# A change to a kernel

A Trainium2 kernel in raw Bass. Each change is traced through the code before it is run; then its result is given, and at the end why.

## The inputs

The reference program's inputs, by name, type and shape:

~~~text
x: float32 [4, 512, 256]
ctx_1024: float32 [4, 512, 256]
itok_BxS2_4_31999: int32 [4, 512]
ctxb_2048x64: float32 [4, 512, 64]
mask_1xS2_bf0: bool [1, 512]
L0_xattn_m_norm_w: float32 [256]
L0_xattn_in_proj_w: float32 [256, 1288]
L0_xattn_conv_w: float32 [768, 4]
L0_xattn_conv_b: float32 [768]
L0_xattn_dt_bias: float32 [8]
L0_xattn_A_log: float32 [8]
L0_xattn_D_skip: float32 [8]
L0_xattn_gnorm_w: float32 [512]
L0_xattn_out_proj_w: float32 [512, 256]
L0_xattn_ca_ln_w: float32 [256]
L0_xattn_ca_ln_b: float32 [256]
L0_xattn_Wq: float32 [256, 256]
L0_xattn_Wk: float32 [256, 256]
L0_xattn_Wv: float32 [256, 256]
L0_xattn_Wo: float32 [256, 256]
L1_xattn_W_q: float32 [256, 128]
L1_xattn_W_k: float32 [256, 128]
L1_xattn_W_v: float32 [256, 128]
L1_xattn_W_o: float32 [128, 256]
L1_xattn_w1: float32 [256, 256]
L1_xattn_b1: float32 [256]
L1_xattn_w2: float32 [256, 256]
L1_xattn_b2: float32 [256]
L2_xattn_q_norm_g: float32 [256]
L2_xattn_q_norm_b: float32 [256]
L2_xattn_kv_norm_g: float32 [256]
L2_xattn_kv_norm_b: float32 [256]
L2_xattn_Wq: float32 [256, 256]
L2_xattn_Wk: float32 [256, 256]
L2_xattn_Wv: float32 [256, 256]
L2_xattn_Wo: float32 [256, 256]
L2_xattn_bo: float32 [256]
L3_xattn_A: float32 [64, 64]
L3_xattn_Bmat: float32 [256, 64]
L3_xattn_Cmat: float32 [64, 256]
L3_xattn_W_in: float32 [256, 256]
L3_xattn_b_in: float32 [256]
L3_xattn_W_qkv: float32 [768, 256]
L3_xattn_b_qkv: float32 [768]
L3_xattn_W_o: float32 [256, 256]
L3_xattn_b_o: float32 [256]
L3_xattn_W_prog: float32 [256, 64]
L3_xattn_b_prog: float32 [256]
L3_xattn_g1: float32 [256]
L3_xattn_beta1: float32 [256]
L3_xattn_g2: float32 [256]
L3_xattn_beta2: float32 [256]
~~~

## The kernel

This version passes the check below. Parts that the changes do not touch are left out, as marked.

~~~python
from contextlib import ExitStack
import numpy as np
import concourse.bass as bass
from concourse import mybir
F32 = mybir.dt.float32
BF16 = mybir.dt.bfloat16
I32 = mybir.dt.int32
ALU = mybir.AluOpType
ACT = mybir.ActivationFunctionType
AX = mybir.AxisListType.X
P = 128
NB = 4
T = 512
D = 256
KD = D // P
NCH = T // P
NT = NB * NCH
EPS = 1e-5
DI = 512
NST = 128
HM = 8
HP = DI // HM
XBC = DI + 2 * NST
XG = XBC // P
# ... lines 25 to 31 left out
        self.scale = float(dh) ** -0.5
# ... lines 33 to 45 left out
STAGES = [(c, li, b) for c in range(NCH) for li in range(4) for b in range(NB)]
# ... lines 47 to 64 left out
def pack_plan():
# ... lines 66 to 82 left out
    plan, at = {}, 0
# ... lines 84 to 90 left out
    step = dict(rd=1, rdT=3, rdb=4, on=5, wo=6, add=7)
# ... lines 92 to 95 left out
    step.update(xT=tp + 1, q=tp + 2, qT=tp + 3, u_hT=tp + 3, u_u=tp + 4, u_out=tp + 5)
# ... lines 97 to 103 left out
class Chain:
    def __init__(self, body):
        self.body = body
        self.step = next(body, None)
    def go_on(self, last):
        while self.step is not None and self.step <= last:
            self.step = next(self.body, None)
    def finish(self):
        self.go_on(1000)
def build(nc, x, ctx_in, probs, maskf, pack, kd, vd, out):
    with ExitStack() as stack:
        def sb(name, shape, dt=F32):
            return stack.enter_context(nc.sbuf_tensor(name, shape, dt))
        sems = {}
        def sem(name):
            if name not in sems:
                sems[name] = stack.enter_context(nc.semaphore(name))
            return sems[name]
        W = sb("W", [P, NPACK])
        def w(name, parts=None):
            a, n = PLAN[name]
            v = W[:, a:a + n]
            return v if parts is None else v.rearrange("p (k n) -> p k n", k=parts)
        def col(name, i):
            a, n = PLAN[name]
            return W[:, a + i:a + i + 1]
        def wide(ap, n):
            return ap.unsqueeze(2).to_broadcast([P, ap.shape[1], n])
        RES = sb("RES", [P, NT, D])
        res_by_b = RES[:, :, :].rearrange("p (c b) d -> p c b d", b=NB)
        CX = sb("CX", [P, NT, D])
        XT = CX[:, :, :].rearrange("p a d -> p (a d)").rearrange("p (k b t) -> p k b t", k=KD, b=NB)
        UTraw = sb("UT", [P, (T + 1) * NB])
        SSraw = sb("SS", [P, T * NB])
        R2 = sb("R2", [S3, P + 1, NB])
        th3 = sb("th3", [S3, NB])
        UT = UTraw[0:S3, :].rearrange("p (t b) -> p t b", b=NB)
        SS = SSraw[0:S3 + NB, :].rearrange("p (t b) -> p t b", b=NB)
        m_rows = sb("m_rows", [P, T], BF16)
        ones_b = sb("ones_b", [P, P], BF16)
        at2 = sb("at2", [S3, P])
        cm = sb("cm", [S3 + NB, D])
        pmT = sb("pmT", [S3, NB])
        negA = sb("negA", [P, HM])
        bq3 = sb("bq3", [P, KD])
        st = [sb(f"st{i}", [P, 12]) for i in range(2)]
        nmax = sb("nmax", [P, 32])
        den = sb("den", [P, 32])
        rden = sb("rden", [P, 8])
        arena = sb("arena", [P, 17920])
        class Carve:
            def __init__(self, ap):
                self.ap, self.used = ap, 0
            def take(self, n):
                self.used += n
                assert self.used <= self.ap.shape[1]
                return self.ap[:, self.used - n:self.used]
        a0 = Carve(arena[:, :])
        NX = a0.take(NT * D).rearrange("p (a d) -> p a d", a=NT)
        KS = [a0.take(KG * P).rearrange("p (g n) -> p g n", g=KG) for _ in range(2)]
        VS = [a0.take(VW) for _ in range(2)]
        cT = [[a0.take(KD * P).rearrange("p (k n) -> p k n", k=KD) for _ in range(3)] for _ in range(2)]
        cn = [a0.take(D) for _ in range(2)]
        keep = a0.take(T)
        pb = a0.take(NB * NCH * S3).rearrange("p (b k s) -> p b k s", b=NB, k=NCH)
        early = a0.take(6 * T)[0:1, :]
        m_row = early[:, 0:T]
        m_tmp = early[:, T:4 * T].rearrange("p (i n) -> p i n", i=3)
        m_part = early[:, 4 * T:6 * T].bitcast(BF16)[:, 0:3 * T].rearrange("p (i n) -> p i n", i=3)
        stx = sb("stx", [P, 3, NB, NCH])
        a1 = Carve(arena[:, :])
        xc = [a1.take(XG * T).rearrange("p (g t) -> p g t", g=XG) for _ in range(NB)]
        rest = a1.used
        NF = 5
        xpad = [a1.take(T + CONV - 1) for _ in range(NF)]
        acc = [a1.take(T) for _ in range(NF)]
        front_w = Carve(W[:, PLAN["wk0"][0]:PLAN["wprog3"][0]])
        tmp_f = front_w.take(T)
        dts = UTraw[:, 0:12 * NT * HM].rearrange("p (i a h) -> p i a h", i=12, a=NT)
        Hst = SSraw[:, :].rearrange("p (b n) -> p b n", b=NB)
# ... lines 184 to 194 stand in the diff
                self.st = sb(f"stm{i}", [P, 4])
# ... lines 196 to 201 stand in the diff
        Vs = [a3.take(NCH * (D + 16)).rearrange("p (k n) -> p k n", k=NCH) for _ in range(4)]
        PT = a3.take(8 * NCH * P).rearrange("p (u k n) -> p u k n", u=8, k=NCH)
        Pr = a3.take(4 * T).rearrange("p (u n) -> p u n", u=4)
        xrow = [a3.take(D) for _ in range(NB)]
        qT = [a3.take(4 * P).rearrange("p (q n) -> p q n", q=4) for _ in range(NB)]
        nrm = [a3.take(D) for _ in range(2)]
        xT = [a3.take(KD * P).rearrange("p (k n) -> p k n", k=KD) for _ in range(2)]
        hT = [a3.take(KD * P).rearrange("p (k n) -> p k n", k=KD) for _ in range(2)]
        orows = [a3.take(D) for _ in range(2)]
        oT = [a3.take(4 * P).rearrange("p (q n) -> p q n", q=4) for _ in range(2)]
        rdw = a3.take(2 * P)
        rdb = [a3.take(2 * P) for _ in range(2)]
        ps = stack.enter_context(nc.psum_tensor("ps", [P, 8, 512], F32))
        bank = [[ps[:, 4 * s + i, :] for i in range(4)] for s in range(2)]
        psT = ps[:, 4, :]
        psX = [ps[:, 5, :], ps[:, 6, :]]
        psR = ps[:, 7, :]
        ident = w("ident")
        block = stack.enter_context(nc.Block())
        def conv_index(f):
            b, g = divmod(f, XG)
            return b * (XG - 1) + g
        def silu_order():
            due = {}
            for f in range(NB * XG):
# ... lines 227 to 237 stand in the diff
                active.append((Chain(chain_of(None, b)), -12 + 3 * (b // 2)))
            for tick in range(-12, 0):
                for chain, since in active:
                    chain.go_on(2 * (tick - since) + 1)
            for tick in range(4 * NQ + 4):
                for o in CHAINS_AT.get(tick, ()):
                    active.append((Chain(chain_of(o, STAGES[OCTETS[o][0]][2])), tick))
                emit(tick)
                for chain, since in active:
                    chain.go_on(2 * (tick - since) + 1)
                active = [(chain, since) for chain, since in active if chain.step is not None]
            for chain, since in active:
                chain.finish()
        @block.sync
        def _(sp):
# ... lines 253 to 262 left out
            for i in range(3):
                for g in range(4):
                    sp.dma_start(m_rows[32 * g + i:32 * g + i + 1, :], m_part[0:1, i, :]).then_inc(sem("mask_rows"), 16)
            for k in range(NT):
                b, kt = divmod(k, NCH)
# ... lines 268 to 270 left out
            for s in range(2):
                sp.wait_ge(sem(f"c_st{s}"), 32 * NT // 2)
            sp.wait_ge(sem("m_x1"), NT)
            sp.wait_ge(sem("zeroed"), 3)
            for G, (c, li, b) in enumerate(STAGES):
# ... lines 276 to 282 left out
            for i in range((NCH - 1) * NB):
                sp.wait_ge(sem("o_row"), i + 1)
                c, b = divmod(i, NB)
                sp.dma_start(out[b, c * P:(c + 1) * P, :], RES[:, i, :]).then_inc(sem("o_out"), 16)
            for b in range(NB):
                sp.wait_ge(sem("o_row"), (NCH - 1) * NB + b + 1)
                sp.dma_start(out[b, T - P:, :], RES[:, (NCH - 1) * NB + b, :]).then_inc(sem("o_out"), 16)
            sp.wait_ge(sem("o_out"), 16 * NT)
        @block.gpsimd
        def _(pool):
# ... lines 293 to 295 left out
            pool.memset(Hst[:, :, :], 0.0)
            pool.memset(R2[:, 0, :], 0.0)
            pool.memset(ones_b[:, :], 1.0).then_inc(sem("zeroed"), 1)
            def root(dst, src, name, n):
                pool.wait_ge(sem(f"{name}_ve"), n)
                nc.gpsimd.tensor_tensor(dst, src, w("neghalf"), ALU.pow).then_inc(sem(f"{name}_rs"), 1)
            pool.wait_ge(sem("par0"), 16)
            for k in range(NT + 2):
                if k < NT:
                    root(st[k % 2][:, 9:10], st[k % 2][:, 8:9], "c", k + 1)
                if k >= NCH and (k - 2) % NCH == NCH - 1:
                    b = (k - 2) // NCH
                    pool.wait_ge(sem("x_ve"), b + 1)
                    nc.gpsimd.tensor_tensor(stx[:, 2, b, :], stx[:, 1, b, :], w("neghalf").to_broadcast([P, NCH]),
                                            ALU.pow).then_inc(sem("x_rs"), 1)
            pool.wait_ge(sem("par_rest"), 32)
            pool.wait_ge(sem("xt_kept"), 8)
            for i in range(2):
                pool.wait_ge(sem(f"c_st{i}"), 32 * NT // 2)
            for i in range(NF):
                ins = pool.memset(xpad[i][:, 0:CONV - 1], 0.0)
            ins.then_inc(sem("zeroed"), 1)
            for b in range(NB):
                f = b * XG + XG - 1
                pool.wait_ge(sem("m_fa"), f + 1)
                for k in range(CONV - 1):
                    if b or k:
                        pool.wait_ge(sem("m_fcp"), b * (CONV - 1) + k)
                    nc.gpsimd.tensor_scalar(tmp_f, xpad[f % NF][:, k:k + T], col("convw", (XG - 1) * CONV + k), None,
# ... lines 325 to 354 stand in the diff
            ins.then_inc(sem("zeroed"), 1)
            pool.memset(UT[:, 0, :], 0.0).then_inc(sem("zeroed"), 1)
            def norm(kind, n, i):
                root(st[i][:, 9:10], st[i][:, 8:9], kind, n)
            def chain_of(o, b):
                if o is None:
                    yield next_steps(1)["stats"]
                    norm("pre", b + 1, b % 2)
                    return
                G, wq = OCTETS[o]
                c, li, _ = STAGES[G]
                if LAYERS[li].quads != 2 * (wq + 1):
                    return
# ... lines 368 to 376 left out
        def _(act):
            act.wait_ge(sem("par0"), 16)
            act.wait_ge(sem("mod_mm"), 1)
            nc.scalar.copy(pmT[:, :], ps[0:S3, 1, 0:NB]).then_inc(sem("mod_pmT"), 1)
            act.wait_ge(sem("mod_dve"), 7)
            def ctx_ev(k):
                X, s = bank[k % 2], k % 2
# ... lines 384 to 386 left out
                nc.scalar.copy(cT[s][0].rearrange("p k n -> p (k n)"), X[0][:, 0:D])
                for i, (g, bb) in ((1, ("kvg2", "kvb2")), (2, ("g31", "b31"))):
                    for kk in range(KD):
                        ins = nc.scalar.activation(cT[s][i][:, kk, :], X[0][:, D + kk * P:D + (kk + 1) * P], ACT.Identity,
                                                   bias=col(bb, kk), scale=col(g, kk))
                ins.then_inc(sem("c_ev"), 1)
            def ctx_rows(k):
                X, s = bank[k % 2], k % 2
# ... lines 395 to 397 left out
                nc.scalar.copy(KS[s][:, 3:5, :], X[2][:, 0:D].rearrange("p (g n) -> p g n", g=2))
                for g in range(2):
                    nc.scalar.activation(KS[s][:, 5 + g, :], X[2][:, D + g * P:D + (g + 1) * P],
                                         ACT.Identity, bias=col("bk3", g))
                act.wait_ge(sem("c_proj"), 4 * k + 3)
                nc.scalar.copy(VS[s][:, 0:384], X[3][:, 0:384]).then_inc(sem("c_act"), 1)
            ctx_ev(0)
            for k in range(NT):
                if k + 1 < NT:
# ... lines 407 to 409 left out
            nc.scalar.activation(dts[:, 0, 0, :], w("alog"), ACT.Exp).then_inc(sem("m_exp"), 1)
            for i in range(4):
                b, cp = 2 * (i // 2) + 1, i % 2
                act.wait_ge(sem("xt_tp"), 2 * b + cp + 1)
                nc.scalar.copy(XT[:, :, b, cp * 256:(cp + 1) * 256],
                               ps[:, 2 * b + cp, :].rearrange("p (k t) -> p k t", k=KD)).then_inc(sem("xt_kept"), 1)
            act.wait_ge(sem("m_soft"), 3)
            nc.scalar.activation(dts[:, 3, :, :], dts[:, 2, :, :], ACT.Exp).then_inc(sem("m_exp"), 1)
            act.wait_ge(sem("zeroed"), 2)
            act.wait_ge(sem("xt_kept"), 8)
            for i in range(2):
                act.wait_ge(sem(f"c_st{i}"), 32 * NT // 2)
            def silu(f):
                b, g = divmod(f, XG)
                if g == XG - 1:
                    act.wait_ge(sem("m_fcp"), (b + 1) * (CONV - 1))
                else:
                    act.wait_ge(sem("m_fc"), (conv_index(f) + 1) * (CONV - 1))
                nc.scalar.activation(xc[b][:, g, :], acc[f % NF], ACT.Silu).then_inc(sem("m_silu"), 1)
            for f in range(NB * XG + 4):
                if f < NB * XG:
                    X, g = ps[:, (f + 1) % 8, :], f % XG
                    act.wait_ge(sem("m_in"), f + 1)
                    if f >= NF:
                        act.wait_ge(sem("m_silu"), 1 + max(i for i, h in enumerate(
                            h for at in sorted(SILU_AT) for h in SILU_AT[at]) if h == f - NF))
                    nc.scalar.copy(xpad[f % NF][:, CONV - 1:], X)
                    nc.scalar.activation(acc[f % NF], X, ACT.Identity, bias=col("convb", g),
# ... lines 438 to 474 stand in the diff
            def evac_xT(name, n, i, g=None, bias=None):
                act.wait_ge(sem(f"{name}_xtp"), n)
                src = psX[i]
                if g is None:
                    nc.scalar.copy(xT[i].rearrange("p k n -> p (k n)"), src[:, 0:D]).then_inc(sem(f"{name}_xT"), 1)
                else:
                    for kk in range(KD):
                        ins = nc.scalar.activation(xT[i][:, kk, :], src[:, kk * P:(kk + 1) * P], ACT.Identity,
                                                   bias=col(bias, kk), scale=col(g, kk))
                    ins.then_inc(sem(f"{name}_xT"), 1)
            def queries(l, n, b, step):
                i = b % 2
                yield step["xT"]
# ... lines 488 to 490 left out
                if l is L3:
                    for gi in range(2):
                        ins = nc.scalar.activation(qT[b][:, gi, :], psX[i][:, D + gi * P:D + (gi + 1) * P], ACT.Identity,
                                                   bias=bq3[:, gi:gi + 1], scale=l.scale)
                else:
                    src = psX[i][:, 0:4 * P] if l is L2 else psX[i][:, D:2 * D]
                    ins = nc.scalar.activation(qT[b][:, 0:l.quads, :].rearrange("p q n -> p (q n)"), src, ACT.Copy,
                                               scale=l.scale)
                ins.then_inc(sem(f"{l.name}_qT"), 1)
            def chain_of(o, b):
# ... lines 501 to 504 left out
                c, li, _ = STAGES[G]
# ... lines 506 to 509 left out
                nc.scalar.copy(rdb[i], psX[i][:, D:2 * D]).then_inc(sem("rdb"), 1)
                if l.quads != 2 * (wq + 1):
                    return
                if li == 1:
# ... lines 514 to 517 left out
                    for g in range(KD):
                        ins = nc.scalar.activation(hT[i][:, g, :], psX[i][:, D + g * P:D + (g + 1) * P], ACT.Relu,
                                                   bias=col("b1", g))
# ... lines 521 to 538 left out
                nc.scalar.copy(UT[:, c * P + 1:(c + 1) * P + 1, b], psX[i][0:S3, 0:P]).then_inc(sem("u_out"), 1)
                if c + 1 < NCH:
                    yield from queries(L0, n + NB, b, next_steps(NEXT))
            def tanh_step(c, j):
# ... lines 543 to 546 left out
                nc.scalar.activation(th3[:, :], psR[0:S3, NB * j:NB * (j + 1)], ACT.Tanh,
                                     scale=0.5).then_inc(sem("r_th"), 1)
            def weights_of(Q, a):
# ... lines 550 to 553 left out
                nc.scalar.activation(Pr[:, a, :], ps[:, a, :], ACT.Exp, bias=nmax[:, u % 32:u % 32 + 1],
                                     accum_out=den[:, u % 32:u % 32 + 1]).then_inc(sem("u_exp"), 1)
# ... lines 556 to 578 left out
        def _(dve):
# ... lines 580 to 582 left out
            nc.vector.tensor_scalar(m_tmp[:, 0, :], m_row[:, :].bitcast(I32), -1e9, None, ALU.mult).then_inc(sem("mod_dve"), 1)
# ... lines 584 to 594 left out
            nc.vector.tensor_tensor(cm[S3:, :], ps[S3:S3 + NB, 0, 0:D], w("bprog3")[S3:S3 + NB, :], ALU.add).then_inc(sem("mod_dve"), 1)
            own = dict(stats=0, sums=0)
            def norm_stats(kind, n, i, src):
                own["stats"] += 2
                nc.vector.bn_stats(st[i][:, 0:6], src).then_inc(sem("norm_stats"), 1)
                dve.wait_ge(sem("norm_stats"), own["stats"] - 1)
                nc.vector.bn_aggr(st[i][:, 6:8], st[i][:, 0:6]).then_inc(sem("norm_stats"), 1)
                dve.wait_ge(sem("norm_stats"), own["stats"])
                nc.vector.tensor_scalar(st[i][:, 8:9], st[i][:, 7:8], EPS, None, ALU.add).then_inc(sem(f"{kind}_ve"), 1)
            def norm_rows(kind, n, i, src, dst):
                dve.wait_ge(sem(f"{kind}_rs"), n)
                nc.vector.tensor_scalar(dst, src, st[i][:, 6:7], st[i][:, 9:10], ALU.subtract,
                                        ALU.mult).then_inc(sem(f"{kind}_nrm"), 1)
# ... lines 608 to 622 left out
            def ctx_values(k):
# ... lines 624 to 627 left out
                nc.vector.tensor_tensor(VS[s][:, 640:896], X[0][:, 256:512], w("bv3"), ALU.add).then_inc(sem("c_dve"), 1)
            def x_square(k):
# ... lines 630 to 632 left out
                nc.vector.tensor_tensor_reduce(out=NX[:, c * NB + b, :], in0=RES[:, c * NB + b, :], in1=RES[:, c * NB + b, :],
                                               scale=1.0, scalar=0.0, op0=ALU.mult, op1=ALU.add,
                                               accum_out=stx[:, 0, b, c:c + 1]).then_inc(sem("x_ss"), 1)
                if c == NCH - 1:
                    dve.wait_ge(sem("x_ss"), k + 1)
                    nc.vector.tensor_scalar(stx[:, 1, b, :], stx[:, 0, b, :], 1.0 / D, EPS, ALU.mult,
                                            ALU.add).then_inc(sem("x_ve"), 1)
            def x_rows(k):
                b, c = divmod(k, NCH)
                dve.wait_ge(sem("x_rs"), b + 1)
                nc.vector.tensor_scalar(NX[:, c * NB + b, :], RES[:, c * NB + b, :], stx[:, 2, b, c:c + 1], None,
                                        ALU.mult).then_inc(sem("x_nrm"), 1)
# ... lines 645 to 658 left out
                nc.vector.tensor_scalar(w("inw", KD)[:, kk, :], w("inw", KD)[:, kk, :], col("mnorm", kk), None, ALU.mult)
            nc.vector.tensor_scalar(at2[:, :], W[0:S3, PLAN["at3"][0]:PLAN["at3"][0] + P], 0.5, None, ALU.mult)
            nc.vector.tensor_scalar(bq3[:, :], w("bq3"), L3.scale, None, ALU.mult)
            nc.vector.tensor_copy(cm[0:S3, :], W[0:S3, PLAN["cmat3"][0]:PLAN["cmat3"][0] + D]).then_inc(sem("weights"), 1)
            dve.wait_ge(sem("m_exp"), 1)
            nc.vector.tensor_scalar(negA[:, :], dts[:, 0, 0, :], -1.0, None, ALU.mult).then_inc(sem("weights"), 1)
            for i in range(4):
                b, cp = 2 * (i // 2), i % 2
                dve.wait_ge(sem("xt_tp"), 2 * b + cp + 1)
                nc.vector.tensor_copy(XT[:, :, b, cp * 256:(cp + 1) * 256],
                                      ps[:, 2 * b + cp, :].rearrange("p (k t) -> p k t", k=KD)).then_inc(sem("xt_kept"), 1)
            for k in range(4):
                nc.vector.tensor_scalar(w("outw", 4)[:, k, :], w("outw", 4)[:, k, :], col("gnorm", k), None, ALU.mult)
            d = lambda k: dts[:, k, :, :]
            dve.wait_ge(sem("m_dt0"), 1)
            dve.wait_ge(sem("weights"), 2)
            nc.vector.tensor_tensor(d(0), ps[:, 0, 0:NT * HM].rearrange("p (a h) -> p a h", a=NT),
                                    w("dtb").unsqueeze(1).to_broadcast([P, NT, HM]), ALU.add).then_inc(sem("m_soft"), 1)
            dve.wait_ge(sem("m_soft"), 1)
            nc.vector.tensor_scalar(d(1), d(0), 0.0, None, ALU.max).then_inc(sem("m_soft"), 1)
            dve.wait_ge(sem("m_soft"), 2)
            nc.vector.scalar_tensor_tensor(d(2), d(1), -2.0, d(0), ALU.mult, ALU.add).then_inc(sem("m_soft"), 1)
            dve.wait_ge(sem("m_exp"), 2)
            nc.vector.tensor_scalar(d(4), d(3), 2.0, None, ALU.add).then_inc(sem("m_soft"), 1)
            dve.wait_ge(sem("m_soft"), 4)
            nc.vector.reciprocal(d(9), d(4)).then_inc(sem("m_soft"), 1)
            dve.wait_ge(sem("m_soft"), 5)
            nc.vector.tensor_tensor(d(5), d(3), d(9), ALU.mult).then_inc(sem("m_soft"), 1)
            dve.wait_ge(sem("m_soft"), 6)
            nc.vector.tensor_tensor(d(6), d(5), d(5), ALU.mult).then_inc(sem("m_soft"), 1)
            dve.wait_ge(sem("m_soft"), 7)
            nc.vector.tensor_scalar(d(7), d(6), 1.0 / 19, None, ALU.mult).then_inc(sem("m_soft"), 1)
            for n, q in enumerate((17, 15, 13, 11, 9, 7, 5, 3)):
                dve.wait_ge(sem("m_soft"), n + 8)
                nc.vector.scalar_tensor_tensor(d(7), d(7), 1.0 / q, d(6), ALU.add, ALU.mult).then_inc(sem("m_soft"), 1)
            dve.wait_ge(sem("m_soft"), 16)
            nc.vector.scalar_tensor_tensor(d(8), d(7), 1.0, d(5), ALU.add, ALU.mult).then_inc(sem("m_soft"), 1)
            dve.wait_ge(sem("m_soft"), 17)
            nc.vector.scalar_tensor_tensor(d(10), d(8), 2.0, d(1), ALU.mult, ALU.add).then_inc(sem("m_soft"), 1)
            dve.wait_ge(sem("m_soft"), 18)
            nc.vector.tensor_tensor(d(11), d(10), negA[:, :].unsqueeze(1).to_broadcast([P, NT, HM]),
                                    ALU.mult).then_inc(sem("m_soft"), 1)
            for f in range(NB * XG):
                g = f % XG
                if g == XG - 1:
                    continue
                dve.wait_ge(sem("m_fa"), f + 1)
                dve.wait_ge(sem("zeroed"), 2)
                for k in range(CONV - 1):
                    if k:
# ... lines 709 to 758 stand in the diff
                norm_stats(kind, n, i, src)
                yield step["nrm"]
                if freed:
                    dve.wait_ge(sem(freed[0]), freed[1])
                norm_rows(kind, n, i, src, nrm[i])
            def add(dst, src, other, name, n):
                nc.vector.tensor_tensor(dst, src, other, ALU.add).then_inc(sem(name), 1)
                dve.wait_ge(sem(name), n)
            def add_more(dst, src, other):
                own["sums"] += 1
                add(dst, src, other, "row_sum", own["sums"])
            def chain_of(o, b):
                if o is None:
                    yield from queries("pre", b + 1, b % 2, RES[:, b, :], next_steps(1), ("L0_xtp", b - 1) if b >= 2 else None)
                    return
                G, wq = OCTETS[o]
                c, li, _ = STAGES[G]
                l, i, n, step = LAYERS[li], b % 2, turn_side(G), after_steps(li)
                X, row, res = psX[i], xrow[b], RES[:, c * NB + b, :]
# ... lines 778 to 784 left out
                nc.vector.tensor_copy(rdw.rearrange("p (h n) -> p h n", h=8), wide(rden[:, :], 32)).then_inc(sem("rdw"), 1)
# ... lines 786 to 788 left out
                nc.vector.tensor_tensor(oT[i][:, 2 * wq:2 * wq + 2, :].rearrange("p a n -> p (a n)"), X[:, 0:D], rdb[i],
                                        ALU.mult).then_inc(sem("on"), 1)
                if l.quads != 2 * (wq + 1):
                    return
                yield step["add"]
                dve.wait_ge(sem(f"{l.name}_op"), n)
                if li == 0:
                    add(row, res, X[:, D:2 * D], "x2", n)
                if li == 1:
                    add(row, row, X[:, D:2 * D], "x3", n)
# ... lines 799 to 803 left out
                if li == 2:
                    nc.vector.tensor_tensor(orows[i], X[:, D:2 * D], w("bo2"), ALU.add).then_inc(sem("L2_pre"), 1)
# ... lines 806 to 815 left out
            def silu_step(c, j):
                n = c * P + j
                dve.wait_ge(sem("r_th"), n + 1)
                nc.vector.scalar_tensor_tensor(R2[:, j + 1, :], th3[:, :], 1.0, psR[0:S3, NB * j:NB * (j + 1)],
                                               ALU.add, ALU.mult).then_inc(sem("r_r"), 1)
# ... lines 821 to 851 left out
            nc.vector.tensor_scalar(R2[:, 0, :], R2[:, 0, :], 0.5, None, ALU.mult).then_inc(sem("e_half"), 1)
            for i in range((NCH - 1) * NB):
                dve.wait_ge(sem("o_mm"), i + 1)
                nc.vector.tensor_tensor(RES[:, i, :], RES[:, i, :], ps[:, i % 4, 0:D], ALU.add).then_inc(sem("o_row"), 1)
            dve.wait_ge(sem("e_r"), P)
            nc.vector.tensor_tensor(SS[0:S3, T - P:, :], R2[:, 1:, :], UT[:, T - P + 1:, :], ALU.add).then_inc(sem("e_half"), 1)
            for b in range(NB):
                dve.wait_ge(sem("o_mm"), (NCH - 1) * NB + b + 1)
                row = RES[:, (NCH - 1) * NB + b, :]
                nc.vector.tensor_tensor(row, row, ps[:, b, 0:D], ALU.add).then_inc(sem("o_row"), 1)
        @block.tensor
        def _(pe):
            mm = nc.tensor.matmul
# ... lines 865 to 872 left out
            mm(ps[S3:S3 + NB, 0, 0:D], pmT[:, :], W[0:S3, a:a + D], start=True, stop=True).then_inc(sem("mod_mm"), 1)
            def turn(dst, src, n):
                for k in range(n):
                    ins = nc.tensor.transpose(dst[:, k * P:(k + 1) * P], src[:, k * P:(k + 1) * P], ident)
                return ins
# ... lines 878 to 883 left out
            def proj(dst, wname, src, n, parts=KD, at_col=0):
                for kk in range(parts):
                    ins = mm(dst, src[:, kk, :], w(wname, parts)[:, kk, at_col:at_col + n], start=kk == 0, stop=kk == parts - 1)
                return ins
            def ctx_turn(k):
# ... lines 889 to 895 left out
                turn(X[0][:, D:2 * D], cn[k % 2], KD).then_inc(sem("c_tpn"), 1)
            def ctx_project(k):
# ... lines 898 to 906 left out
                proj(X[3][:, 0:256], "wv0", cT[s][0], 256)
                proj(X[3][:, 256:384], "wv1", cT[s][0], 128).then_inc(sem("c_proj"), 1)
                proj(X[0][:, 0:256], "wv2", cT[s][1], 256)
                proj(X[0][:, 256:512], "wv3", cT[s][2], 256).then_inc(sem("c_proj"), 1)
            pe.wait_ge(sem("mod_dve"), 7)
            ctx_turn(0)
            for k in range(NT):
                if k + 1 < NT:
# ... lines 915 to 919 left out
            pe.wait_ge(sem("c_dve"), NT)
            pe.wait_ge(sem("c_keys"), NT)
            for b in range(NB):
                pe.wait_ge(sem("x_nrm"), NCH * (b + 1))
                for cp in range(2):
                    X = ps[:, 2 * b + cp, :].rearrange("p (k c n) -> p k c n", k=KD, c=2)
                    for kk in range(KD):
                        for cc in range(2):
                            ins = nc.tensor.transpose(X[:, kk, cc, :], NX[:, (2 * cp + cc) * NB + b, kk * P:(kk + 1) * P], ident)
# ... lines 929 to 931 left out
            inw = w("inw", KD)
            for k in range(NT):
                c, b = divmod(k, NB)
                for kk in range(KD):
                    ins = mm(ps[:, 0, k * HM:(k + 1) * HM], XT[:, kk, b, c * P:(c + 1) * P], inw[:, kk, DI + XBC:], start=kk == 0,
                             stop=kk == KD - 1)
            ins.then_inc(sem("m_dt0"), 1)
            for f in range(NB * XG):
                b, g = divmod(f, XG)
                X = ps[:, (f + 1) % 8, :]
                if f == 7:
                    pe.wait_ge(sem("m_soft"), 1)
                if f >= 8:
                    pe.wait_ge(sem("m_fa"), f - 7)
# ... lines 946 to 1000 stand in the diff
                yield step["tp"]
                if freed:
                    pe.wait_ge(sem(freed[0]), freed[1])
                if kind:
                    pe.wait_ge(sem(f"{kind}_nrm"), n)
                    turn(psX[i], nrm[i], KD).then_inc(sem(f"{l.name}_xtp"), 1)
                else:
                    pe.wait_ge(sem("x2"), n)
                    turn(psX[i], xrow[b], KD).then_inc(sem(f"{l.name}_xtp"), 1)
                yield step["q"]
                pe.wait_ge(sem(f"{l.name}_xT"), n)
                dst = psX[i] if l is L2 else psX[i][:, D:]
                proj_T(dst, f"wq{LAYERS.index(l)}", xT[i], l.quads).then_inc(sem(f"{l.name}_q"), 1)
            def chain_of(o, b):
# ... lines 1015 to 1018 left out
                c, li, _ = STAGES[G]
# ... lines 1020 to 1023 left out
                turn(X[:, D:], rdw, 2).then_inc(sem("rdT"), 1)
# ... lines 1025 to 1028 left out
                proj(X[:, D:2 * D], f"wo{li}", oT[i], D, 4 if l is L2 else 2).then_inc(sem(f"{l.name}_op"), 1)
                if li == 1:
                    yield step["f_tp"]
                    pe.wait_ge(sem("x3"), n)
                    turn(X, xrow[b], KD).then_inc(sem("f_xtp"), 1)
# ... lines 1034 to 1038 left out
                    proj(X[:, 0:D], "w2", hT[i], D).then_inc(sem("f_o"), 1)
# ... lines 1040 to 1044 left out
                turn(X, nrm[i], KD).then_inc(sem("u_xtp"), 1)
# ... lines 1046 to 1089 left out
            def turn_weights(Q, a):
# ... lines 1091 to 1097 left out
                turn((psT, ps[:, 0, :], psT, psT)[a], Pr[:, a, :], NCH).then_inc(sem("u_tp"), 1)
# ... lines 1099 to 1144 left out
            for j in range(P):
# ... lines 1146 to 1150 left out
                if odd == 3 and i < (NCH - 1) * NB:
# ... lines 1152 to 1154 left out
                    mm(ps[:, i % 4, 0:D], SS[:, c * P:(c + 1) * P, b], cm[:, :], start=True, stop=True).then_inc(sem("o_mm"), 1)
            pe.wait_ge(sem("o_row"), (NCH - 1) * NB)
            pe.wait_ge(sem("e_half"), 2)
            for b in range(NB):
                mm(ps[:, b, 0:D], SS[:, T - P:, b], cm[:, :], start=True, stop=True).then_inc(sem("o_mm"), 1)
# ... lines 1160 to 1238 left out
~~~

## The check

Each version is built for the chip and then run in the instruction-level simulator with its race detector on. The run must end, and the outputs must be finite and agree with the reference within bounds. A version can fail by a data race, a semaphore race, a deadlock, NaN or inf, wrong values, a read of memory that it has not written, or a refusal by the build. The simulator fills memory that was never written with NaN and refuses most reads of bytes that still belong to an earlier tile.

## Change 1, to the kernel above

~~~diff
--- before.py
+++ after.py
@@ -184,11 +184,8 @@
         a2 = Carve(arena[:, rest:])
         class Room:
             def __init__(self, at, seg, i):
-                self.y, self.y2, self.xdt, self.zt, self.xr = (at.take(DI) for _ in range(5))
-                big = at.take(HM * P)
-                self.dAm = big.rearrange("p (h n) -> p h n", h=HM)
-                self.xw = big[:, DI:]
-                self.uT = big[:, 0:DI].rearrange("p (k n) -> p k n", k=4)
+                self.y, self.y2, self.xdt, self.zt, self.xr, self.xw, uT = (at.take(DI) for _ in range(7))
+                self.uT = uT.rearrange("p (k n) -> p k n", k=4)
                 self.seg = seg.rearrange("p (h n) -> p h n", h=HM)
                 self.dec = sb(f"dec{i}", [P, 3, HM])
                 self.BG = sb(f"BG{i}", [P, 2, P])
@@ -196,6 +193,7 @@
         seg0 = a2.take(HM * P)
         seg1 = a2.take(HM * P)
         rooms = [Room(Carve(W[:, PLAN["wk0"][0]:PLAN["wprog3"][0]]), seg0, 0), Room(a2, seg1, 1)]
+        dAm = sb("dAm", [P, HM, P])
         a3 = Carve(arena[:, :])
         kroom = Carve(W[:, PLAN["wk0"][0]:PLAN["kvg2"][0]])
         Ks = [kroom.take(KD * T).rearrange("p (g t) -> p g t", g=KD) for _ in range(4)]
@@ -227,11 +225,6 @@
                 due.setdefault(f + (4 if f % XG == XG - 1 else 2), []).append(f)
             return due
         SILU_AT = silu_order()
-        def tiles_in_turn(body, gap=6):
-            chains = [Chain(body(k)) for k in range(NT)]
-            for step in range(gap * NT + 20):
-                for k, chain in enumerate(chains):
-                    chain.go_on(step - gap * k)
         def ticks(emit, chain_of):
             active = []
             for b in range(NB):
@@ -325,30 +318,8 @@
                                             ALU.mult).then_inc(sem("m_ftp"), 1)
                     pool.wait_ge(sem("m_ftp"), b * (CONV - 1) + k + 1)
                     nc.gpsimd.tensor_tensor(acc[f % NF], acc[f % NF], tmp_f, ALU.add).then_inc(sem("m_fcp"), 1)
-            def mamba(k):
-                r = rooms[k % 2]
-                yield 0
-                pool.wait_ge(sem("m_soft"), 19)
-                pool.wait_ge(sem("m_silu"), NB * XG)
-                if k >= 2:
-                    pool.wait_ge(sem("m_out"), k - 1)
-                nc.gpsimd.tensor_tensor(r.dAm, w("tri_le").unsqueeze(1).to_broadcast([P, HM, P]),
-                                        wide(dts[:, 11, k, :], P), ALU.mult).then_inc(sem("m_dAm"), 1)
-                yield 3
-                pool.wait_ge(sem("m_xr"), k + 1)
-                if k >= 2:
-                    pool.wait_ge(sem("m2_ss"), k - 1)
-                nc.gpsimd.tensor_tensor(r.y2.rearrange("p (h n) -> p h n", h=HM),
-                                        r.xr.rearrange("p (h n) -> p h n", h=HM),
-                                        wide(w("dskip"), HP), ALU.mult).then_inc(sem("m_xD"), 1)
-                pool.wait_ge(sem("m_xdt"), k + 1)
-                pool.wait_ge(sem("m_dec"), k + 1)
-                nc.gpsimd.tensor_tensor(r.xw.rearrange("p (h n) -> p h n", h=HM),
-                                        r.xdt.rearrange("p (h n) -> p h n", h=HM),
-                                        wide(r.dec[:, 1, :], HP), ALU.mult).then_inc(sem("m_xw"), 1)
-                yield 6
-                root(r.st[:, 2:3], r.st[:, 1:2], "m2", k + 1)
-            tiles_in_turn(mamba)
+            for k in range(NT):
+                root(rooms[k % 2].st[:, 2:3], rooms[k % 2].st[:, 1:2], "m2", k + 1)
             pool.wait_ge(sem("m_x1"), NT)
             for v in Vs:
                 ins = pool.memset(v[:, :, P:], 0.0)
@@ -438,37 +409,53 @@
                                          scale=col("convw", g * CONV + CONV - 1)).then_inc(sem("m_fa"), 1)
                 for h in SILU_AT.get(f, ()):
                     silu(h)
-            def mamba(k):
+            def masked_dA(k):
+                for h in range(HM):
+                    ins = nc.scalar.activation(dAm[:, h, :], w("tri_le"), ACT.Identity, scale=dts[:, 11, k, h:h + 1])
+                ins.then_inc(sem("m_dAm"), 1)
+            act.wait_ge(sem("m_soft"), 19)
+            masked_dA(0)
+            for k in range(NT + 1):
                 r, X = rooms[k % 2], bank[k % 2]
-                yield 1
-                act.wait_ge(sem("m_rows"), 2 * k + 1)
-                act.wait_ge(sem("m_silu"), NB * XG)
-                if k >= 2:
-                    act.wait_ge(sem("m_intra"), k - 1)
-                    act.wait_ge(sem("m_H"), k - 1)
-                    act.wait_ge(sem("m_xw"), k - 1)
-                for i in range(2):
-                    nc.scalar.activation(r.seg[:, 4 * i:4 * i + 4, :].rearrange("p g n -> p (g n)"), X[1 + i], ACT.Exp)
-                nc.scalar.activation(r.dec[:, :, :].rearrange("p g n -> p (g n)"), X[0][:, 256:256 + 3 * HM],
-                                     ACT.Exp).then_inc(sem("m_dec"), 1)
-                yield 2
-                act.wait_ge(sem("m_rows"), 2 * k + 2)
-                if k >= 2:
-                    act.wait_ge(sem("m_state"), k - 1)
-                nc.scalar.copy(r.xr, X[3])
-                nc.scalar.copy(r.BG[:, 0, :], X[0][:, 0:NST]).then_inc(sem("m_xr"), 1)
-                yield 4
-                act.wait_ge(sem("m_z"), 2 * k + 2)
-                if k >= 2:
-                    act.wait_ge(sem("m_y3"), k - 1)
-                nc.scalar.activation(r.zt, X[3], ACT.Tanh, scale=0.5).then_inc(sem("m_zt"), 1)
-                yield 6
-                act.wait_ge(sem("m_y3"), k + 1)
-                nc.scalar.activation(r.y2, r.y, ACT.Square, accum_out=r.st[:, 0:1]).then_inc(sem("m2_ss"), 1)
-                yield 9
-                act.wait_ge(sem("m_utp"), k + 1)
-                nc.scalar.copy(r.uT.rearrange("p k n -> p (k n)"), X[1]).then_inc(sem("m_uT"), 1)
-            tiles_in_turn(mamba)
+                if k < NT:
+                    act.wait_ge(sem("m_rows"), 2 * k + 1)
+                    if k >= 2:
+                        act.wait_ge(sem("m_Hd"), k - 1)
+                    nc.scalar.activation(r.dec[:, :, :].rearrange("p g n -> p (g n)"), X[0][:, 256:256 + 3 * HM],
+                                         ACT.Exp).then_inc(sem("m_dec"), 1)
+                    if k >= 2:
+                        act.wait_ge(sem("m_intra"), k - 1)
+                    for i in range(2):
+                        ins = nc.scalar.activation(r.seg[:, 4 * i:4 * i + 4, :].rearrange("p g n -> p (g n)"), X[1 + i], ACT.Exp)
+                    ins.then_inc(sem("m_E"), 1)
+                    act.wait_ge(sem("m_rows"), 2 * k + 2)
+                    if k >= 2:
+                        act.wait_ge(sem("m_state"), k - 1)
+                    nc.scalar.copy(r.BG[:, 0, :], X[0][:, 0:NST])
+                    nc.scalar.copy(r.xr, X[3]).then_inc(sem("m_xr"), 1)
+                if k:
+                    act.wait_ge(sem("m_utp"), k)
+                    if k >= 3:
+                        act.wait_ge(sem("m_out"), k - 2)
+                    nc.scalar.copy(rooms[(k - 1) % 2].uT.rearrange("p k n -> p (k n)"), bank[(k - 1) % 2][1]).then_inc(sem("m_uT"), 1)
+                if k < NT:
+                    act.wait_ge(sem("m_xr"), k + 1)
+                    for h in range(HM):
+                        ins = nc.scalar.activation(r.y2[:, h * HP:(h + 1) * HP], r.xr[:, h * HP:(h + 1) * HP], ACT.Identity,
+                                                   scale=col("dskip", h))
+                    ins.then_inc(sem("m_xD"), 1)
+                    act.wait_ge(sem("m_z"), 2 * k + 2)
+                    nc.scalar.activation(r.zt, X[3], ACT.Tanh, scale=0.5).then_inc(sem("m_zt"), 1)
+                    act.wait_ge(sem("m_xdt"), k + 1)
+                    act.wait_ge(sem("m_dec"), k + 1)
+                    for h in range(HM):
+                        ins = nc.scalar.activation(r.xw[:, h * HP:(h + 1) * HP], r.xdt[:, h * HP:(h + 1) * HP], ACT.Identity,
+                                                   scale=r.dec[:, 1, h:h + 1])
+                    ins.then_inc(sem("m_xw"), 1)
+                    if k + 1 < NT:
+                        masked_dA(k + 1)
+                    act.wait_ge(sem("m_y3"), k + 1)
+                    nc.scalar.activation(r.y2, r.y, ACT.Square, accum_out=r.st[:, 0:1]).then_inc(sem("m2_ss"), 1)
             act.wait_ge(sem("m_x1"), NT)
             nc.scalar.copy(SS[S3:, :, :], w("eyeb")[S3:S3 + NB, :].unsqueeze(1).to_broadcast([NB, T, NB])
                            ).then_inc(sem("picks"), 1)
@@ -709,50 +696,49 @@
                         dve.wait_ge(sem("m_fc"), conv_index(f) * (CONV - 1) + k)
                     nc.vector.scalar_tensor_tensor(acc[f % NF], xpad[f % NF][:, k:k + T], col("convw", g * CONV + k),
                                                    acc[f % NF], ALU.mult, ALU.add).then_inc(sem("m_fc"), 1)
-            def mamba(k):
+            hv = lambda a: a.rearrange("p (h n) -> p h n", h=HM)
+            for k in range(NT + 1):
                 r, X, b = rooms[k % 2], bank[k % 2], k % NB
-                hv = lambda a: a.rearrange("p (h n) -> p h n", h=HM)
-                yield 3
-                dve.wait_ge(sem("m_xr"), k + 1)
-                dve.wait_ge(sem("m_dec"), k + 1)
-                nc.vector.tensor_tensor(r.BG[:, 1, :], X[0][:, P:2 * P], w("tri_le"), ALU.mult).then_inc(sem("m_GT"), 1)
-                if k >= 2:
-                    dve.wait_ge(sem("m_H"), k - 1)
-                nc.vector.tensor_tensor(hv(r.xdt), hv(r.xr), wide(dts[:, 10, k, :], HP), ALU.mult).then_inc(sem("m_xdt"), 1)
-                dve.wait_ge(sem("m_GT"), k + 1)
-                nc.vector.tensor_tensor(r.seg, r.seg, r.BG[:, 1, :].unsqueeze(1).to_broadcast([P, HM, P]),
-                                        ALU.mult).then_inc(sem("m_M"), 1)
-                yield 5
-                dve.wait_ge(sem("m_z"), 2 * k + 1)
-                if k >= 2:
-                    dve.wait_ge(sem("m_utp"), k - 1)
-                nc.vector.tensor_tensor(hv(r.y), hv(X[1]), wide(r.dec[:, 0, :], HP), ALU.mult).then_inc(sem("m_y"), 1)
-                dve.wait_ge(sem("m_zt"), k + 1)
-                nc.vector.scalar_tensor_tensor(r.zt, r.zt, 1.0, X[3], ALU.add, ALU.mult).then_inc(sem("m_zs"), 1)
-                dve.wait_ge(sem("m_y"), 3 * k + 1)
-                dve.wait_ge(sem("m_xD"), k + 1)
-                nc.vector.tensor_tensor(r.y, r.y, r.y2, ALU.add).then_inc(sem("m_y"), 1)
-                dve.wait_ge(sem("m_y"), 3 * k + 2)
-                dve.wait_ge(sem("m_intra"), k + 1)
-                nc.vector.tensor_tensor(r.y, r.y, X[2], ALU.add).then_inc(sem("m_y"), 1)
-                dve.wait_ge(sem("m_y"), 3 * k + 3)
-                dve.wait_ge(sem("m_zs"), k + 1)
-                nc.vector.tensor_tensor(r.y, r.y, r.zt, ALU.mult).then_inc(sem("m_y3"), 1)
-                yield 6
-                dve.wait_ge(sem("m2_ss"), k + 1)
-                nc.vector.tensor_scalar(r.st[:, 1:2], r.st[:, 0:1], 0.25 / DI, EPS, ALU.mult, ALU.add).then_inc(sem("m2_ve"), 1)
-                dve.wait_ge(sem("m_xw"), k + 1)
-                nc.vector.tensor_tensor(hv(r.xdt), hv(Hst[:, b, :]), wide(r.dec[:, 2, :], HP), ALU.mult).then_inc(sem("m_Hd"), 1)
-                yield 7
-                dve.wait_ge(sem("m2_rs"), k + 1)
-                nc.vector.tensor_scalar(r.y, r.y, r.st[:, 2:3], 0.5, ALU.mult, ALU.mult).then_inc(sem("m_un"), 1)
-                dve.wait_ge(sem("m_Hd"), k + 1)
-                dve.wait_ge(sem("m_state"), k + 1)
-                nc.vector.tensor_tensor(Hst[:, b, :], r.xdt, X[3], ALU.add).then_inc(sem("m_H"), 1)
-                yield 11
-                dve.wait_ge(sem("m_out"), k + 1)
-                nc.vector.tensor_tensor(RES[:, k, :], RES[:, k, :], X[0][:, 0:D], ALU.add).then_inc(sem("m_x1"), 1)
-            tiles_in_turn(mamba)
+                if k:
+                    q = rooms[(k - 1) % 2]
+                    dve.wait_ge(sem("m2_rs"), k)
+                    nc.vector.tensor_scalar(q.y, q.y, q.st[:, 2:3], 0.5, ALU.mult, ALU.mult).then_inc(sem("m_un"), 1)
+                if k < NT:
+                    dve.wait_ge(sem("m_xr"), k + 1)
+                    nc.vector.tensor_tensor(r.BG[:, 1, :], X[0][:, P:2 * P], w("tri_le"), ALU.mult).then_inc(sem("m_GT"), 1)
+                    dve.wait_ge(sem("m_GT"), k + 1)
+                    nc.vector.tensor_tensor(r.seg, r.seg, r.BG[:, 1, :].unsqueeze(1).to_broadcast([P, HM, P]),
+                                            ALU.mult).then_inc(sem("m_M"), 1)
+                    if k >= 2:
+                        dve.wait_ge(sem("m_H"), k - 1)
+                    nc.vector.tensor_tensor(hv(r.xdt), hv(r.xr), wide(dts[:, 10, k, :], HP), ALU.mult).then_inc(sem("m_xdt"), 1)
+                    dve.wait_ge(sem("m_z"), 2 * k + 1)
+                    if k >= 2:
+                        dve.wait_ge(sem("m_utp"), k - 1)
+                    nc.vector.tensor_tensor(hv(r.y), hv(X[1]), wide(r.dec[:, 0, :], HP), ALU.mult).then_inc(sem("m_y"), 1)
+                    dve.wait_ge(sem("m_zt"), k + 1)
+                    nc.vector.scalar_tensor_tensor(r.zt, r.zt, 1.0, X[3], ALU.add, ALU.mult).then_inc(sem("m_zs"), 1)
+                    dve.wait_ge(sem("m_y"), 3 * k + 1)
+                    dve.wait_ge(sem("m_xD"), k + 1)
+                    nc.vector.tensor_tensor(r.y, r.y, r.y2, ALU.add).then_inc(sem("m_y"), 1)
+                if k:
+                    dve.wait_ge(sem("m_out"), k)
+                    nc.vector.tensor_tensor(RES[:, k - 1, :], RES[:, k - 1, :], bank[(k - 1) % 2][0][:, 0:D],
+                                            ALU.add).then_inc(sem("m_x1"), 1)
+                if k < NT:
+                    dve.wait_ge(sem("m_y"), 3 * k + 2)
+                    dve.wait_ge(sem("m_intra"), k + 1)
+                    nc.vector.tensor_tensor(r.y, r.y, X[2], ALU.add).then_inc(sem("m_y"), 1)
+                    dve.wait_ge(sem("m_y"), 3 * k + 3)
+                    dve.wait_ge(sem("m_zs"), k + 1)
+                    nc.vector.tensor_tensor(r.y, r.y, r.zt, ALU.mult).then_inc(sem("m_y3"), 1)
+                    dve.wait_ge(sem("m_xw"), k + 1)
+                    nc.vector.tensor_tensor(hv(r.xdt), hv(Hst[:, b, :]), wide(r.dec[:, 2, :], HP), ALU.mult).then_inc(sem("m_Hd"), 1)
+                    dve.wait_ge(sem("m2_ss"), k + 1)
+                    nc.vector.tensor_scalar(r.st[:, 1:2], r.st[:, 0:1], 0.25 / DI, EPS, ALU.mult, ALU.add).then_inc(sem("m2_ve"), 1)
+                    dve.wait_ge(sem("m_Hd"), k + 1)
+                    dve.wait_ge(sem("m_state"), k + 1)
+                    nc.vector.tensor_tensor(Hst[:, b, :], r.xdt, X[3], ALU.add).then_inc(sem("m_H"), 1)
             dve.wait_ge(sem("m_x1"), NT)
             def queries(kind, n, i, src, step, freed=None):
                 yield step["stats"]
@@ -946,55 +932,56 @@
                 for kk in range(KD):
                     ins = mm(X, inw[:, kk, DI + g * P:DI + (g + 1) * P], XT[:, kk, b, :], start=kk == 0, stop=kk == KD - 1)
                 ins.then_inc(sem("m_in"), 1)
-            def mamba(k):
+            pe.wait_ge(sem("m_fa"), NB * XG)
+            for k in range(NT + 1):
                 r, X = rooms[k % 2], bank[k % 2]
-                c, b = divmod(k, NB)
+                c, b = divmod(min(k, NT - 1), NB)
                 part = slice(c * P, (c + 1) * P)
                 xs = xc[b]
-                yield 0
-                pe.wait_ge(sem("m_dAm"), k + 1)
-                pe.wait_ge(sem("m_fa"), NB * XG)
-                if k >= 2:
-                    pe.wait_ge(sem("m_x1"), k - 1)
-                    pe.wait_ge(sem("m_H"), k - 1)
-                for i in range(2):
-                    mm(X[1 + i], w("tri_gt"), r.dAm[:, 4 * i:4 * i + 4, :].rearrange("p h n -> p (h n)"),
-                       start=True, stop=True)
-                for q, name in enumerate(("tri_le", "tri_gt", "ones")):
-                    ins = mm(X[0][:, 256 + q * HM:256 + (q + 1) * HM], w(name), dts[:, 11, k, :], start=True, stop=True)
-                ins.then_inc(sem("m_rows"), 1)
-                pe.wait_ge(sem("m_silu"), NB * XG)
-                for g in range(4):
-                    nc.tensor.transpose(X[3][:, g * P:(g + 1) * P], xs[:, g, part], ident)
-                pe.wait_ge(sem("m_dec"), k + 1)
-                nc.tensor.transpose(X[0][:, 0:P], xs[:, 4, part], ident)
-                mm(X[0][:, P:2 * P], xs[:, 4, part], xs[:, 5, part], start=True, stop=True).then_inc(sem("m_rows"), 1)
-                yield 3
-                if c:
-                    pe.wait_ge(sem("m_H"), k - NB + 1)
-                mm(X[1], xs[:, 5, part], Hst[:, b, :], start=True, stop=True).then_inc(sem("m_z"), 1)
-                pe.wait_ge(sem("m_xr"), k + 1)
-                for kk in range(KD):
-                    ins = mm(X[3], XT[:, kk, b, part], inw[:, kk, 0:DI], start=kk == 0, stop=kk == KD - 1)
-                ins.then_inc(sem("m_z"), 1)
-                yield 4
-                pe.wait_ge(sem("m_M"), k + 1)
-                pe.wait_ge(sem("m_xdt"), k + 1)
-                for h in range(HM):
-                    ins = mm(X[2][:, h * HP:(h + 1) * HP], r.seg[:, h, :], r.xdt[:, h * HP:(h + 1) * HP], start=True,
-                             stop=True)
-                ins.then_inc(sem("m_intra"), 1)
-                yield 6
-                pe.wait_ge(sem("m_xw"), k + 1)
-                pe.wait_ge(sem("m_zs"), k + 1)
-                mm(X[3], r.BG[:, 0, :], r.xw, start=True, stop=True).then_inc(sem("m_state"), 1)
-                yield 8
-                pe.wait_ge(sem("m_un"), k + 1)
-                turn(X[1], r.y, 4).then_inc(sem("m_utp"), 1)
-                yield 10
-                pe.wait_ge(sem("m_uT"), k + 1)
-                proj(X[0][:, 0:D], "outw", r.uT, D, 4).then_inc(sem("m_out"), 1)
-            tiles_in_turn(mamba)
+                if k < NT:
+                    pe.wait_ge(sem("m_dAm"), k + 1)
+                    if k >= 2:
+                        pe.wait_ge(sem("m_uT"), k - 1)
+                        pe.wait_ge(sem("m_x1"), k - 1)
+                        pe.wait_ge(sem("m_H"), k - 1)
+                    for i in range(2):
+                        mm(X[1 + i], w("tri_gt"), dAm[:, 4 * i:4 * i + 4, :].rearrange("p h n -> p (h n)"),
+                           start=True, stop=True)
+                    for q, name in enumerate(("tri_le", "tri_gt", "ones")):
+                        ins = mm(X[0][:, 256 + q * HM:256 + (q + 1) * HM], w(name), dts[:, 11, k, :], start=True, stop=True)
+                    ins.then_inc(sem("m_rows"), 1)
+                    if k == 0:
+                        pe.wait_ge(sem("m_silu"), NB * XG)
+                    for g in range(4):
+                        nc.tensor.transpose(X[3][:, g * P:(g + 1) * P], xs[:, g, part], ident)
+                    pe.wait_ge(sem("m_dec"), k + 1)
+                    nc.tensor.transpose(X[0][:, 0:P], xs[:, 4, part], ident)
+                    mm(X[0][:, P:2 * P], xs[:, 4, part], xs[:, 5, part], start=True, stop=True).then_inc(sem("m_rows"), 1)
+                if k:
+                    pe.wait_ge(sem("m_un"), k)
+                    turn(bank[(k - 1) % 2][1], rooms[(k - 1) % 2].y, 4).then_inc(sem("m_utp"), 1)
+                if k < NT:
+                    pe.wait_ge(sem("m_E"), k + 1)
+                    if c:
+                        pe.wait_ge(sem("m_H"), k - NB + 1)
+                    mm(X[1], xs[:, 5, part], Hst[:, b, :], start=True, stop=True).then_inc(sem("m_z"), 1)
+                    pe.wait_ge(sem("m_xr"), k + 1)
+                    for kk in range(KD):
+                        ins = mm(X[3], XT[:, kk, b, part], inw[:, kk, 0:DI], start=kk == 0, stop=kk == KD - 1)
+                    ins.then_inc(sem("m_z"), 1)
+                if k:
+                    pe.wait_ge(sem("m_uT"), k)
+                    proj(bank[(k - 1) % 2][0][:, 0:D], "outw", rooms[(k - 1) % 2].uT, D, 4).then_inc(sem("m_out"), 1)
+                if k < NT:
+                    pe.wait_ge(sem("m_M"), k + 1)
+                    pe.wait_ge(sem("m_xdt"), k + 1)
+                    for h in range(HM):
+                        ins = mm(X[2][:, h * HP:(h + 1) * HP], r.seg[:, h, :], r.xdt[:, h * HP:(h + 1) * HP], start=True,
+                                 stop=True)
+                    ins.then_inc(sem("m_intra"), 1)
+                    pe.wait_ge(sem("m_xw"), k + 1)
+                    pe.wait_ge(sem("m_zs"), k + 1)
+                    mm(X[3], r.BG[:, 0, :], r.xw, start=True, stop=True).then_inc(sem("m_state"), 1)
             pe.wait_ge(sem("m_x1"), NT)
             def queries(kind, l, n, b, step, freed=None):
                 i = b % 2
~~~

### Trace

**1. The diff in order.**
- `Room`: `big` goes. `xw` and `uT` become separate 512-column takes (seven in all), and one shared `dAm = sb("dAm", [P, HM, P])` appears.
- `tiles_in_turn` goes.
- Pool: its dAm, xD and xw work goes, and only `root(... "m2", k + 1)` stays.
- ACT: `masked_dA`, a new `m_E`, per-head activations for y2 and xw, and one loop over `NT + 1`.
- DVE: the tile steps are rearranged. `m_un` moves to the head of the next trip and `m_x1` to its middle.
- PE: the same kind of rearrangement, on `bank[k % 2]` and `bank[(k - 1) % 2]`.

**2. Space.** Room 0 formerly took 5·512 + 1024 = 3584 columns, and now takes 7·512 = 3584. In the arena, `rest` = 4·6·512 = 12288, which leaves 5632. The use is 1024 + 1024 + 3584 = 5632, which fits exactly. `dAm` adds 8·128·4 = 4096 bytes per partition. `NPACK` is left out, so the full sum cannot be formed. One semaphore is added.

**3. Operand legality.** `nc.scalar.activation(dAm[:, h, :], w("tri_le"), ACT.Identity, scale=dts[:, 11, k, h:h + 1])` is [128,128] with a [P,1] scale. The y2 heads use `col("dskip", h)`, the xw heads `r.dec[:, 1, h:h + 1]`, each 64 wide. The Trainium skill (ScalarE: Activation LUTs) gives `func(scale * in + bias)` with pointer scales, so the products equal the removed Pool multiplies. `dts[:, 11]` is the 19th `m_soft`: 8 after the first d(7), 16 after the series, then 17, 18, 19. ACT waits for 19, and DVE issues it before its conv loop.

**4. Can the reordered queues block?** Trip k=0: PE needs `m_dAm` 1 (given), issues `m_rows` 1, and waits `m_dec` 1. ACT gives dec, then E. PE gives `m_rows` 2, and ACT gives xr. PE passes `m_E` 1 and `m_xr` 1, giving `m_z` 1 and 2. DVE gives GT, M, xdt, y. ACT gives xD, zt, xw. DVE gives zs and y+y2. PE gives intra, and state after `m_xw` and `m_zs`. ACT issues `masked_dA(1)` and waits `m_y3` 1. DVE gives y3, Hd, passes `m2_ss` 1, then ve and H 1.

Trip k=1: PE runs its rows, then needs `m_un` 1. DVE starts with `m2_rs` 1, which Pool gives from `m2_ve` 1, already sent. PE gives utp 1. ACT has passed xr 2 and copies uT. PE does `m_z` 3 and 4, then waits `m_uT` 1 and gives out 1. DVE reaches `m_out` 1 after `m_zt` 2, which needs only `m_z` 4. PE then needs M, xdt, zs and xw, all before or independent of that DVE wait. No cycle appears.

Trip k=7: after `m_dAm` 8, PE's next waits are `m_uT` 6, `m_x1` 6 and `m_H` 6. They come from ACT trip 6, DVE trip 6 and DVE trip 5. ACT needs `m_Hd` 6 and `m_intra` 6 (trip 5) and `m_out` 5 (PE trip 5). With c=1, `m_H` 4 is long past.

Trip k=16: PE does turn(15) after `m_un` 16 and proj(15) after `m_uT` 16. ACT waits utp 16 and out 14. DVE waits out 16 and raises `m_x1` to 16. It drains.

**5. PSUM banks, per tile k.**
- X[0]: dec is read before PE's transpose (`m_dec`). ACT's BG read ends before DVE's GT read, because DVE waits `m_xr`, which follows BG on the FIFO ACT queue. The projection follows `m_un` and `m_uT`. The reuse at k+2 waits `m_x1` k+1, the last reader.
- X[1]: is the z matmul ahead of ACT's exponentials? `pe.wait_ge(sem("m_E"), k + 1)` orders it. The later transpose waits `m_un`, after DVE's read; k+2 reuse waits `m_uT` k+1.
- X[2]: intra waits `m_M`, which follows `m_xr`, which follows both exponentials. DVE's read precedes `m_H` k+1.
- X[3]: the z projection waits `m_xr`. The state matmul waits `m_zs`, after both tanh and the DVE read. Reuse waits `m_H`.
- At k=0, `m_fa` 24 covers the conv readers.

No pair of engines is left open on a bank.

**6. Shared dAm.** Could ACT overwrite it under PE's matmul? `masked_dA(k + 1)` comes after ACT's `m_rows` 2k+1 wait, and that increment follows both dAm matmuls in PE order. For k=0 to 1: `m_rows` 1, then the write. Ordered. PE reads tile k only at `m_dAm` k+1.

**7. Room buffers two tiles later.** Take k=2 against tile 0.
- dec: DVE's last read is Hd, and ACT waits `m_Hd` 1. ACT's own xw read preceded it.
- seg: read by intra; `m_intra` 1.
- BG and xw: `m_state` 1.
- xr: DVE's xdt read ended before ACT's earlier `m_xdt` 1 wait; ACT's y2 read precedes `m_xD` 1, which DVE awaited before the `m_y3` 1 that ACT waited for.
- y2: DVE's read precedes `m_y3` 1, waited on ACT. The Square write is ACT's own, and utp 1, waited in trip 1, implies that it ended.
- zt: `m_y3` 1.
- xdt: DVE waits `m_H` 1, having passed `m_intra` 1 and `m_xw` 1.
- y: `m_utp` 1.
- uT: at k=3 it overwrites tile 0's, with `m_out` 1.
- st: ACT rewrites column 0 after utp 1. DVE rewrites column 1 after `m2_rs` 1. Pool rewrites column 2 after a `m2_ve` issued behind the `m_un` reader.

**8. Removed `m_silu` waits on ACT and Pool.** seg0 lies at rest+0..1024, over xpad[0] and xpad[1] (515 columns each). Is any conv reader still open at the first exponential? Every `silu(f)` waited on ACT for the last `m_fc` or `m_fcp` of its f, so all xpad readers are finished. Room 1 covers acc columns, but its first writes follow `m_rows` 4 or later values, and PE passed `m_silu` 24 in trip 0. Room 0's y is `tmp_f`; DVE's y write follows `m_xr` 1, hence `m_silu` 24 and Pool's last `m_fcp`.

**9. Same-engine reads and moved reads.** ACT's y2 waits `m_xr`, its xw waits `m_dec`, DVE's M waits `m_GT`, and each y step waits `m_y`. DVE's y reads dec without `m_dec`, but `m_xr` is a later ACT increment. M reads seg under the same `m_xr`. PE reads `dts[:, 11]` behind `m_dAm`, hence after `m_soft` 19. Hst: the zeroes are covered through `m_fa` (ACT waited `zeroed` 2), later chunks by `m_H` k-3, and DVE's overwrite follows the `m_z` 2k+1 wait.

**10. Counts and exit.** `m_y` gets two increments before `m_x1` and one after, so 3k+1, 3k+2 and 3k+3 hold. Each semaphore touched has one incrementing engine. `m_x1` 16 comes after `m_H` 16 and `m_out` 16, so the later users of arena, W, SS and UT are behind every tile access. The visible `m2`, `m_xD`, `m_xw` and `m_dAm` waits all still have a producer.

**11. Weighing.** No fault was reached. The riskiest new access is the single `dAm` rewritten one tile ahead, which `act.wait_ge(sem("m_rows"), 2 * k + 1)` closes. Next is z into X[1], closed by `m_E`. What remains is the unseen SBUF total with 4 KiB more. The forecast is a pass.

Verdict before the run: it passes the check (chance of passing: 90 in 100).

### Result

The version passed the check. It also gave the right result on a Trainium2 chip.

## Why change 1 passed

A near version failed with a data race:

~~~text
RaceCondition: Single-core race (core 0)
READ(W) without proper synchronization with prior op WRITE(W) which is Activation instruction #236, but this READ is only synchronized with Activation instructions through #232.
Prior Instruction I-1020 : ACT TensorCopy out=[dt.float32@W_set+2178:[[16430, 128], [1, 512]]] in=[dt.float32@ps_set+1536:[[4096, 128], [1, 512]]]  update:S[m_xr]++1
Current Instruction I-1021 : ACT Activation out=[dt.float32@W_set+642:[[16430, 128], [1, 64]]] in=[dt.float32@W_set+2178:[[16430, 128], [1, 64]], 0, dt.float32@W_set+7504:[[16430, 128], [1, 1]], 0] func=ActivationFunctionType.Identity 
~~~

From that version to this one:

~~~diff
--- before.py
+++ after.py
@@ -440,4 +440,5 @@
                     nc.scalar.copy(rooms[(k - 1) % 2].uT.rearrange("p k n -> p (k n)"), bank[(k - 1) % 2][1]).then_inc(sem("m_uT"), 1)
                 if k < NT:
+                    act.wait_ge(sem("m_xr"), k + 1)
                     for h in range(HM):
                         ins = nc.scalar.activation(r.y2[:, h * HP:(h + 1) * HP], r.xr[:, h * HP:(h + 1) * HP], ACT.Identity,
@@ -447,4 +448,5 @@
                     nc.scalar.activation(r.zt, X[3], ACT.Tanh, scale=0.5).then_inc(sem("m_zt"), 1)
                     act.wait_ge(sem("m_xdt"), k + 1)
+                    act.wait_ge(sem("m_dec"), k + 1)
                     for h in range(HM):
                         ins = nc.scalar.activation(r.xw[:, h * HP:(h + 1) * HP], r.xdt[:, h * HP:(h + 1) * HP], ACT.Identity,
~~~

The easiest break is the skip product, which moved from Pool to ACT. The removed Pool code waited `pool.wait_ge(sem("m_xr"), k + 1)` across engines. Now `nc.scalar.copy(r.xr, X[3])` and the activations reading `r.xr` share one queue, so the wait can look needless.

`act.wait_ge(sem("m_xr"), k + 1)` before the y2 loop keeps it right. The near version lacks it. Its message names I-1020, the copy writing W+2178 with `S[m_xr]++1`, and I-1021, the Identity reading 64 columns from W+2178. ACT was known complete only through #232, while the copy is #236. At k = 0 the uT block is skipped, so nothing stands between the two.

The deciding rule, which the message bears out: issue order on ACT's queue is not completion, so the reader needs a wait or an explicit drain. The skill's VectorE page agrees in kind. It measured stale same-engine reads on trn2, one of them a ScalarE accumulator used as the next `scale`. This exact pair on a chip is not run.

The other added line, `act.wait_ge(sem("m_dec"), k + 1)`, guards the `r.dec` scale. The message does not name that pair. PE already waits for `m_dec` before the second `m_rows` increment, which ACT awaits, so the line is likely redundant. Omitting it alone is not run.

The trace in hindsight. The forecast was right. Step 9 decided it: "ACT's y2 waits `m_xr`, its xw waits `m_dec`" names both lines that the near version lacks. Step 11 ranked the shared `dAm` and `m_E` above it, so the place that really broke got only a clause.

Recounted: 5632 columns in step 2, 19 `m_soft` increments in step 3, and at k = 7 the waits 6, 6, 6 and 5 in step 4 all hold.

Step 8's "515 columns each" rests on `CONV`, whose line is left out. Step 2 left the SBUF total open because `NPACK` is not printed; the build settles it. The message's row of 16430 columns now gives W's size.

To carry over. When work moves onto the engine that produces its input, check that a wait that covers the producer's write, or an explicit drain, stands before the first read, since that engine's queue order does not show that the write has finished.
